# Filler transposes on the tensor engine during the expert dispatch scatter, plus removal of an empty semaphore loop

A Trainium2 kernel in raw Bass, reviewed for correctness before it was run.

## The reference

~~~python
import numpy as np
import jax
import jax.numpy as jnp
def _softmax(x, axis=-1):
    return jax.nn.softmax(x, axis=axis)
def _gelu(x):
    return jax.nn.gelu(x, approximate=True)
def _silu(x):
    return jax.nn.silu(x)
def _sigmoid(x):
    return jax.nn.sigmoid(x)
def _layernorm(x, axis=-1, eps=1e-05):
    m = jnp.mean(x, axis=axis, keepdims=True)
    v = jnp.var(x, axis=axis, keepdims=True)
    return (x - m) / jnp.sqrt(v + eps)
def _scatter_add(tgt, idx, src, axis=0):
    return tgt.at[idx].add(src)
def _segment_sum(src, seg, n):
    return jax.ops.segment_sum(src, seg, n)
kernel_name = 'mk_hybrid_d1_jaxref_r8_bfaee2'
def setup_inputs(seed: int=0):
    np.random.seed(seed)
    _w = jnp.asarray
    def _L0_attn_a_setup():
        import jax, jax.numpy as jnp
        import numpy as np
        B, S, HID, NH = (8, 512, 128, 16)
        D = HID // NH
        LN_EPS = 1e-05
        def _l2norm(a):
            n = jnp.sqrt(jnp.sum(a * a, axis=-1, keepdims=True))
            return a / jnp.maximum(n, 1e-12)
        key = jax.random.key(seed)
        ks = jax.random.split(key, 8)
        s = 0.02
        x = jax.random.normal(ks[0], (B, S, HID), jnp.float32)
        Wq = jax.random.normal(ks[1], (HID, NH * D), jnp.float32) * s
        Wk = jax.random.normal(ks[2], (HID, NH * D), jnp.float32) * s
        Wv = jax.random.normal(ks[3], (HID, NH * D), jnp.float32) * s
        Wbeta = jax.random.normal(ks[4], (HID, NH), jnp.float32) * s
        Wg = jax.random.normal(ks[5], (HID, NH * D), jnp.float32) * s
        Wout = jax.random.normal(ks[6], (NH * D, HID), jnp.float32) * s
        ln_g = jnp.ones((NH * D,), jnp.float32)
        ln_b = jnp.zeros((NH * D,), jnp.float32)
        return {'x': x, 'Wq': Wq, 'Wk': Wk, 'Wv': Wv, 'Wbeta': Wbeta, 'Wg': Wg, 'Wout': Wout, 'ln_g': ln_g, 'ln_b': ln_b}
    _L0_attn_a_in = _L0_attn_a_setup()
    def _L0_attn_b_setup():
        import jax, jax.numpy as jnp
        import numpy as np
        B, N, D = (4, 512, 128)
        H, F = (16, 128)
        HD = D // H
        key = jax.random.key(seed)
        k1, k2, k3, k4, k5 = jax.random.split(key, 5)
        x = jax.random.normal(k1, (B, N, D), dtype=jnp.float32)
        W_qkv = jax.random.normal(k2, (3 * D, D), dtype=jnp.float32) * np.sqrt(2.0 / D)
        proj = jax.random.normal(k3, (H, HD, F), dtype=jnp.float32) / np.sqrt(HD)
        W_out = jax.random.normal(k4, (D, D), dtype=jnp.float32) * np.sqrt(2.0 / D)
        b_out = jnp.zeros((D,), dtype=jnp.float32)
        return {'x': x, 'W_qkv': W_qkv, 'proj': proj, 'W_out': W_out, 'b_out': b_out}
    _L0_attn_b_in = _L0_attn_b_setup()
    def _L0_ffn_setup():
        import jax, jax.numpy as jnp
        import numpy as np
        import math
        N_EXP = 8
        TOP_K = 2
        CAPACITY_FACTOR = 1.25
        def _capacity(num_tokens):
            cap = math.floor(TOP_K * CAPACITY_FACTOR * num_tokens / N_EXP)
            cap += cap % 2
            return int(cap)
        key = jax.random.key(seed)
        k1, k2, k3, k4 = jax.random.split(key, 4)
        B, C, d = (4, 128, 128)
        x = jax.random.normal(k1, (B, C, d), dtype=jnp.float32)
        w_g = jax.random.normal(k2, (d, N_EXP), dtype=jnp.float32) * 0.02
        c_fc = jax.random.normal(k3, (N_EXP, d, 4 * d), dtype=jnp.float32) * 0.02
        c_proj = jax.random.normal(k4, (N_EXP, 4 * d, d), dtype=jnp.float32) * 0.02
        return {'x': x, 'w_g': w_g, 'c_fc': c_fc, 'c_proj': c_proj}
    _L0_ffn_in = _L0_ffn_setup()
    _d = {'L0_attn_a_x': _L0_attn_a_in['x'], 'L0_attn_a_Wq': _L0_attn_a_in['Wq'], 'L0_attn_a_Wk': _L0_attn_a_in['Wk'], 'L0_attn_a_Wv': _L0_attn_a_in['Wv'], 'L0_attn_a_Wbeta': _L0_attn_a_in['Wbeta'], 'L0_attn_a_Wg': _L0_attn_a_in['Wg'], 'L0_attn_a_Wout': _L0_attn_a_in['Wout'], 'L0_attn_a_ln_g': _L0_attn_a_in['ln_g'], 'L0_attn_a_ln_b': _L0_attn_a_in['ln_b'], 'L0_attn_b_W_qkv': _L0_attn_b_in['W_qkv'], 'L0_attn_b_proj': _L0_attn_b_in['proj'], 'L0_attn_b_W_out': _L0_attn_b_in['W_out'], 'L0_attn_b_b_out': _L0_attn_b_in['b_out'], 'L0_ffn_w_g': _L0_ffn_in['w_g'], 'L0_ffn_c_fc': _L0_ffn_in['c_fc'], 'L0_ffn_c_proj': _L0_ffn_in['c_proj']}
    _x0 = _d['L0_attn_a_x']
    _d['L0_attn_a_x'] = jax.random.normal(jax.random.fold_in(jax.random.key(seed), 1), (1, 2048, 128), dtype=_x0.dtype)
    del _x0
    return _d
def reference(L0_attn_a_x, L0_attn_a_Wq, L0_attn_a_Wk, L0_attn_a_Wv, L0_attn_a_Wbeta, L0_attn_a_Wg, L0_attn_a_Wout, L0_attn_a_ln_g, L0_attn_a_ln_b, L0_attn_b_W_qkv, L0_attn_b_proj, L0_attn_b_W_out, L0_attn_b_b_out, L0_ffn_w_g, L0_ffn_c_fc, L0_ffn_c_proj):
    def _L0_attn_a_ref(x, Wq, Wk, Wv, Wbeta, Wg, Wout, ln_g, ln_b):
        import jax, jax.numpy as jnp
        import numpy as np
        B, S, HID, NH = (8, 512, 128, 16)
        D = HID // NH
        LN_EPS = 1e-05
        def _l2norm(a):
            n = jnp.sqrt(jnp.sum(a * a, axis=-1, keepdims=True))
            return a / jnp.maximum(n, 1e-12)
        b, s, _ = x.shape
        nh = Wbeta.shape[1]
        d = Wq.shape[1] // nh
        q = _l2norm((x @ Wq).reshape(b, s, nh, d))
        k = _l2norm((x @ Wk).reshape(b, s, nh, d))
        v = (x @ Wv).reshape(b, s, nh, d)
        beta = jax.nn.sigmoid(x @ Wbeta)
        qT = jnp.moveaxis(q, 1, 0)
        kT = jnp.moveaxis(k, 1, 0)
        vT = jnp.moveaxis(v, 1, 0)
        bT = jnp.moveaxis(beta, 1, 0)
        state0 = jnp.zeros((b, nh, d, d), x.dtype)
        def step(state, inp):
            qt, kt, vt, bt = inp
            kk = kt[..., :, None] * kt[..., None, :]
            bb = bt[..., None, None]
            state = state * (1.0 - bb * kk) + bb * (vt[..., :, None] * kt[..., None, :])
            out_t = jnp.einsum('bhij,bhj->bhi', state, qt)
            return (state, out_t)
        _, outs = jax.lax.scan(step, state0, (qT, kT, vT, bT))
        out = jnp.moveaxis(outs, 0, 1).reshape(b, s, nh * d)
        mu = jnp.mean(out, axis=-1, keepdims=True)
        var = jnp.mean((out - mu) ** 2, axis=-1, keepdims=True)
        out = (out - mu) / jnp.sqrt(var + LN_EPS) * ln_g + ln_b
        out = out * jax.nn.silu(x @ Wg)
        return out @ Wout
    def _L0_attn_b_ref(x, W_qkv, proj, W_out, b_out):
        import jax, jax.numpy as jnp
        import numpy as np
        B, N, D = (4, 512, 128)
        H, F = (16, 128)
        HD = D // H
        b, n, d = x.shape
        qkv = x @ W_qkv.T
        q, k, v = jnp.split(qkv, 3, axis=-1)
        reshp = lambda t: t.reshape(b, n, H, HD).transpose(0, 2, 1, 3)
        q, k, v = (reshp(q), reshp(k), reshp(v))
        q_p = jax.nn.elu(jnp.einsum('bhnd,hdf->bhnf', q, proj)) + 1.0
        k_p = jax.nn.elu(jnp.einsum('bhnd,hdf->bhnf', k, proj)) + 1.0
        kv = jnp.einsum('bhnf,bhnd->bhfd', k_p, v)
        attn = jnp.einsum('bhnf,bhfd->bhnd', q_p, kv)
        k_sum = k_p.sum(axis=2)
        z = 1.0 / (jnp.einsum('bhnf,bhf->bhn', q_p, k_sum) + 1e-08)
        attn = attn * z[..., None]
        attn = attn.transpose(0, 2, 1, 3).reshape(b, n, d)
        return attn @ W_out.T + b_out
    def _L0_ffn_ref(x, w_g, c_fc, c_proj):
        import jax, jax.numpy as jnp
        import numpy as np
        import math
        N_EXP = 8
        TOP_K = 2
        CAPACITY_FACTOR = 1.25
        def _capacity(num_tokens):
            cap = math.floor(TOP_K * CAPACITY_FACTOR * num_tokens / N_EXP)
            cap += cap % 2
            return int(cap)
        B, C, d = x.shape
        T = B * C
        cap = _capacity(T)
        xt = x.reshape(T, d)
        logits = xt @ w_g
        top_v, top_i = jax.lax.top_k(logits, TOP_K)
        full = jnp.full_like(logits, -jnp.inf)
        full = full.at[jnp.arange(T)[:, None], top_i].set(top_v)
        probs = jax.nn.softmax(full, axis=-1)
        exp_mask = jax.nn.one_hot(top_i, N_EXP, dtype=jnp.int32)
        exp_mask = jnp.transpose(exp_mask, (1, 0, 2))
        exp_rank = jnp.cumsum(exp_mask.reshape(TOP_K * T, N_EXP), axis=0) - 1
        exp_rank = exp_rank.reshape(TOP_K, T, N_EXP)
        exp_mask = exp_mask * (exp_rank < cap).astype(jnp.int32)
        exp_rank = jnp.sum(exp_mask * exp_rank, axis=-1)
        exp_weights = exp_mask.astype(x.dtype) * probs[None]
        rank_oh = jax.nn.one_hot(exp_rank, cap, dtype=x.dtype)
        cb_weight = jnp.einsum('kte,ktc->tec', exp_weights, rank_oh)
        sec_mask = (cb_weight != 0).astype(x.dtype)
        exp_batches = jnp.einsum('tec,td->ecd', sec_mask, xt)
        h = jax.nn.gelu(jnp.einsum('ecd,edf->ecf', exp_batches, c_fc), approximate=False)
        exp_out = jnp.einsum('ecf,efd->ecd', h, c_proj)
        out = cb_weight.reshape(T, N_EXP * cap) @ exp_out.reshape(N_EXP * cap, d)
        return out.reshape(B, C, d)
    x = L0_attn_a_x
    x = x + _L0_attn_a_ref(_layernorm(x, axis=-1), L0_attn_a_Wq, L0_attn_a_Wk, L0_attn_a_Wv, L0_attn_a_Wbeta, L0_attn_a_Wg, L0_attn_a_Wout, L0_attn_a_ln_g, L0_attn_a_ln_b)
    x = x + _L0_ffn_ref(_layernorm(x, axis=-1), L0_ffn_w_g, L0_ffn_c_fc, L0_ffn_c_proj)
    x = x + _L0_attn_b_ref(_layernorm(x, axis=-1), L0_attn_b_W_qkv, L0_attn_b_proj, L0_attn_b_W_out, L0_attn_b_b_out)
    x = x + _L0_ffn_ref(_layernorm(x, axis=-1), L0_ffn_w_g, L0_ffn_c_fc, L0_ffn_c_proj)
    return x
_drawn_inputs = setup_inputs
def setup_inputs(seed=0):
    import zlib
    import numpy as np
    out = dict(_drawn_inputs(seed))
    spreads = {'L0_attn_a_ln_g': (1.0, 0.6), 'L0_attn_a_ln_b': (0.0, 2.0), 'L0_attn_b_b_out': (0.0, 0.1)}
    factors = {'L0_attn_a_Wv': 2.799, 'L0_attn_a_Wbeta': 23.841, 'L0_attn_b_proj': 3.14}
    for name, (base, spread) in spreads.items():
        noise = np.random.default_rng([zlib.crc32(name.encode()), seed]).standard_normal(out[name].shape)
        drawn = base * np.exp(spread * noise) if base else spread * noise
        out[name] = jnp.asarray(drawn.astype(out[name].dtype))
    for name, factor in factors.items():
        out[name] = (out[name] * factor).astype(out[name].dtype)
    return out
~~~

## The kernel before

This version passed the check below.

Parts that the change does not touch are left out, as marked.

~~~python
from contextlib import ExitStack
import concourse.bass as bass
from concourse import mybir
F32 = mybir.dt.float32
F32R = mybir.dt.float32r
BF16 = mybir.dt.bfloat16
I32 = mybir.dt.int32
ALU = mybir.AluOpType
ACT = mybir.ActivationFunctionType
AX_X = mybir.AxisListType.X
P = 128
TOK = 2048
D = 128
NT = TOK // P
H = 16
HD = D // H
EPS = 1e-5
BK = 512
NB = TOK // BK
TB = BK // P
QKVB = 3 * D + H
CH = 1024
NCH = TOK // CH
NSTEP = NCH * HD
ND = 4
NE = 8
FF = 4 * D
NF = FF // P
CAP = 640
NS = CAP // P
HALF = CAP // 2
KT = 2 * NT
ROW = D + 1
FAR = 65536.0
NG = 4
GH = H // NG
GR = GH * HD
STK = 3 * GR + 1
F = 128
PAIR = 2 * HD + 2
NK = 2 * NT
NQ = 8 * NB
def program(nc, x, Wq, Wk, Wv, Wbeta, Wg, Wout, ln_g, ln_b, W_qkv, proj, W_out, b_out, w_g, c_fc, c_proj, out):
    ctx = ExitStack()
    def sb(name, shape, dt=F32, stack=None):
        return (stack or ctx).enter_context(nc.sbuf_tensor(name, shape, dt))
    def sem(name):
        return ctx.enter_context(nc.semaphore(name))
    with ctx:
        ps = ctx.enter_context(nc.psum_tensor("ps", [P, 8, BK], F32))
        xres = sb("xres", [P, NT, D])
        xn = sb("xn", [P, NT, D])
        xnT = sb("xnT", [P, TOK])
        ident = sb("ident", [P, P])
        ones_bf = sb("ones_bf", [P, P], BF16)
        before_bf = sb("before_bf", [P, P], BF16)
# ... lines 57 to 73 left out
        slots_x = [nc.dram_tensor(f"slots_x{k}", [NE * CAP, ROW], F32).ap() for k in range(2)]
        chosen_y = nc.dram_tensor("chosen_y", [KT * P, D], F32).ap()
# ... lines 76 to 166 left out
        wT_mm, wT_ready = sem("wT_mm"), sem("wT_ready")
        qkv_mm, raw_ready, sq_ready, sumsq, norm_ready = (
            sem(n) for n in ("qkv_mm", "raw_ready", "sq_ready", "sumsq", "norm_ready"))
        rn_clamped, rn_ready, unit_ready, beta_ready, bk_ready = (
            sem(n) for n in ("rn_clamped", "rn_ready", "unit_ready", "beta_ready", "bk_ready"))
        qkv_turned, hi_ready, lo_ready = sem("qkv_turned"), sem("hi_ready"), sem("lo_ready")
        carry_zero = sem("carry_zero")
        krep_ready, krep_used, krep_out, product_pool, vrep_ready, update_ready = (
            sem(n) for n in ("krep_ready", "krep_used", "krep_out", "product_pool", "vrep_ready", "update_ready"))
        decay_ready, scan_done, read_ready, out_ready, oT_ready = (
            sem(n) for n in ("decay_ready", "scan_done", "read_ready", "out_ready", "oT_ready"))
        o_turned, otok_ready, gate_mm, gate_ready, nT_ready, gated_ready, y_mm = (
            sem(n) for n in ("o_turned", "otok_ready", "gate_mm", "gate_ready", "nT_ready", "gated_ready", "y_mm"))
        xres_a = sem("xres_a")
        logit_mm, logit_ready, route_step, prob_ready = (
            sem(n) for n in ("logit_mm", "logit_ready", "route_step", "prob_ready"))
        chosen_ready, count_mm, index_ready, weight_ready, scattered = (
            sem(n) for n in ("chosen_ready", "count_mm", "index_ready", "weight_ready", "scattered"))
        xe_in = [sem(f"xe_in{i}") for i in range(2)]
        ye_out = [sem(f"ye_out{i}") for i in range(2)]
        xe_turned, xeT_ready, h_mm, h_ready, ye_mm, ye_ready = (
            sem(n) for n in ("xe_turned", "xeT_ready", "h_mm", "h_ready", "ye_mm", "ye_ready"))
        rows_made, y_to_ready = sem("rows_made"), sem("y_to_ready")
        got_in = [sem(f"got_in{c}") for c in range(NB)]
        mix_first = sem("mix_first")
        gap_ready, pstklo_ready = sem("gap_ready"), sem("pstklo_ready")
        mixed = sem("mixed")
        v2_mm, k2_mm, q2_mm, v2_ready = (sem(n) for n in ("v2_mm", "k2_mm", "q2_mm", "v2_ready"))
        khi2_ready, klo2_ready, qhi2_ready, qlo2_ready = (
            sem(n) for n in ("khi2_ready", "klo2_ready", "qhi2_ready", "qlo2_ready"))
        stk_in = [sem(f"stk_in{c}") for c in range(NB)]
        pstk_ready, stk_ones, aug_made, bias_added = (
            sem(n) for n in ("pstk_ready", "stk_ones", "aug_made", "bias_added"))
        f_mm, f_exp, f_ready, kv_mm = (sem(n) for n in ("f_mm", "f_exp", "f_ready", "kv_mm"))
        kv_copied, kv_turned, kvl_ready, at_mm, at_ready = (
            sem(n) for n in ("kv_copied", "kv_turned", "kvl_ready", "at_mm", "at_ready"))
        at_turned, den_ready, rden_ready, att_ready, att_turned, attT_ready, o2_mm, xres_b = (
            sem(n) for n in ("at_turned", "den_ready", "rden_ready", "att_ready", "att_turned",
                             "attT_ready", "o2_mm", "xres_b"))
        stored = sem("stored")
        N_CONST = 6
        block = ctx.enter_context(nc.Block())
        x_t = x.rearrange("a (t p) d -> p (a t) d", p=P)
        out_t = out.rearrange("a (t p) d -> p (a t) d", p=P)
        flat = lambda ap: ap.rearrange("p a b -> p (a b)")
        @block.sync
        def _(sp):
            for c in range(NB):
                sp.dma_start(xres[:, TB * c:TB * c + TB, :], x_t[:, TB * c:TB * c + TB, :]).then_inc(x_in[c], 16)
            for n, w in enumerate((Wq, Wk, Wv)):
                sp.dma_start(wall[:, n * D:(n + 1) * D], w).then_inc(w_in, 16)
            sp.dma_start(wall[:, 3 * D:QKVB], Wbeta).then_inc(w_in, 16)
            sp.dma_start(wnat[:, 0:3, :], W_qkv.rearrange("(n p) d -> p n d", p=P)).then_inc(wnat_in, 16)
            sp.dma_start(wnat[:, 3, :], W_out).then_inc(wnat_in, 16)
            sp.dma_start(wgate[:], Wg).then_inc(w_in, 16)
            sp.dma_start(wout[:], Wout).then_inc(w_in, 16)
            sp.dma_start(lng[:], ln_g.rearrange("(p a) -> p a", a=1)).then_inc(w_in, 16)
            sp.dma_start(lnb[:], ln_b.rearrange("(p a) -> p a", a=1)).then_inc(w_in, 16)
            sp.dma_start(wg_sb[:], w_g).then_inc(w_in, 16)
            sp.dma_start(bout_all[:], b_out.unsqueeze(0).broadcast_to((P, D))).then_inc(w_in, 16)
            sp.dma_start(cproj_sb[:], c_proj.rearrange("e (c p) d -> p e c d", p=P)).then_inc(cproj_in, 16)
            sp.wait_ge(zeroed, 1)
            for k in range(2):
                for e in range(NE):
                    sp.dma_start(slots_x[k][e * CAP:(e + 1) * CAP, :].rearrange("(p s) d -> p (s d)", s=NS),
                                 flat(empty_rows[:])).then_inc(slots_clear, 16)
            for j in range(0, KT, 4):
                sp.dma_start(chosen_y[j * P:(j + 4) * P, :].rearrange("(j p) d -> p j d", p=P),
                             empty_rows[:, 0:4, 0:D]).then_inc(y_clear, 16)
            def experts(k):
                if k == 0:
                    sp.wait_ge(xres_a, NB)
                else:
                    sp.wait_ge(xres_b, NB)
                sp.dma_start(cfc_sb[:], c_fc.rearrange("e d f -> d e f")).then_inc(cfc_in, 16)
                if k == 0:
                    sp.wait_ge(zeroed, 2)
                    for r in range(3):
                        for a_ in range(GH):
                            row = GR * r + HD * a_
                            sp.dma_start(projf[row:row + HD, :, a_ * F:(a_ + 1) * F],
                                         proj.rearrange("(g a) d f -> a d g f", a=GH)[a_]).then_inc(proj_in, 16)
                sp.wait_ge(scattered, 16 * KT * (k + 1))
                for e in range(NE):
                    b = e % 2
                    if e >= 2:
                        sp.wait_ge(xe_turned, k * NE + e - 1)
                        sp.wait_ge(y_to_ready, k * NE + e - 1)
                    sp.dma_start(flat(xe[:, b, :, :]),
                                 slots_x[k][e * CAP:(e + 1) * CAP, :].rearrange("(p s) d -> p (s d)", s=NS)
                                 ).then_inc(xe_in[b], 16)
                for b in range(2):
                    sp.wait_ge(ye_out[b], 16 * NS * (NE // 2) * (k + 1))
                if k == 0:
                    sp.wait_ge(pstklo_ready, 1)
                for c in range(NB):
                    for kk in range(2):
                        j = kk * NT + TB * c
                        sp.dma_start(got[:, j:j + TB, :],
                                     chosen_y[j * P:(j + TB) * P, :].rearrange("(j p) d -> p j d", p=P)
                                     ).then_inc(got_in[c], 16)
            experts(0)
            def stack(c, n):
                for g in range(NG):
                    for r, half in enumerate((0, 1, 0)):
                        sp.dma_start(stk[GR * r:GR * (r + 1), c, g, :].bitcast(F32),
                                     part[GR * g:GR * (g + 1), n, half, c * BK:(c + 1) * BK].bitcast(F32)
                                     ).then_inc(stk_in[c], 16)
            for c in range(NB):
                sp.wait_ge(khi2_ready, c + 1)
                sp.wait_ge(klo2_ready, c + 1)
                stack(c, 0)
            for c in range(NB):
                sp.wait_ge(qhi2_ready, c + 1)
                sp.wait_ge(qlo2_ready, c + 1)
                sp.wait_ge(f_mm, 2 * TB * (c + 1))
                stack(c, 1)
            experts(1)
            sp.wait_ge(mixed, 2 * NT)
            sp.dma_start(out_t, xres[:]).then_inc(stored, 16)
            sp.wait_ge(stored, 16)
        @block.gpsimd
        def _(pool):
            pool.memset(empty_rows[:, :, 0:D], 0.0)
            pool.memset(empty_rows[:, :, D:ROW].bitcast(I32), int(FAR)).then_inc(zeroed, 1)
            for ring, free in (
                               ):
                pool.sem_inc(ring, free)
            pool.memset(ident[:], 0.0)
            pool.memset(before_bf[:], -1.0)
            pool.memset(sel_f[:], 0.0)
            for par in range(2):
                by_head = headsum[:, par, :].rearrange("p (h two) -> p h two", two=2)
                pool.memset(by_head[:, :, par], 1.0)
                pool.memset(by_head[:, :, 1 - par], 0.0)
            pool.memset(ones_bf[:], 1.0)
            pool.memset(eps_col[:], EPS)
            pool.memset(first_tile[:], 1.0)
            for e in range(NE):
                pool.memset(expert_base[:, e, :], float(CAP * e))
                pool.memset(low_first[:, :, e], float(NE - e))
            pool.memset(minus_one[:], -1.0).then_inc(const_made, 1)
            pool.wait_ge(const_made, 1)
            pool.affine_select(out=ident[:], in_=ident[:], compare_op=ALU.not_equal, fill=1.0, base=0,
                               pattern=[[-1, P]], channel_multiplier=1).then_inc(const_made, 1)
            pool.affine_select(out=before_bf[:], in_=before_bf[:], compare_op=ALU.is_ge, fill=0.0, base=0,
                               pattern=[[-1, P]], channel_multiplier=1).then_inc(const_made, 1)
            pool.affine_select(out=sel_f[:].rearrange("p i (h j) -> p i h j", j=HD),
                               in_=sel_f[:].rearrange("p i (h j) -> p i h j", j=HD),
                               compare_op=ALU.not_equal, fill=1.0, base=0,
                               pattern=[[-1, HD], [-HD, H], [0, HD]], channel_multiplier=1).then_inc(sel_made, 1)
            for par in range(2):
                by_head = headsum[:, par, :].rearrange("p (h two) -> p h two", two=2)[:, :, par]
                pool.affine_select(out=by_head, in_=by_head, compare_op=ALU.is_ge, fill=0.0, base=0,
                                   pattern=[[-HD, H]], channel_multiplier=1).then_inc(const_made, 1)
            pool.wait_ge(const_made, 5)
            for par in range(2):
                by_head = headsum[:, par, :].rearrange("p (h two) -> p h two", two=2)[:, :, par]
                pool.affine_select(out=by_head, in_=by_head, compare_op=ALU.is_ge, fill=0.0, base=HD - 1,
                                   pattern=[[HD, H]], channel_multiplier=-1)
            pool.memset(first_tile[:, :, 0:1], 0.0).then_inc(const_made, 1)
            def decay_product(n):
                pool.wait_ge(krep_out, n // 2 + 1)
                if n >= ND:
                    pool.wait_ge(scan_done, n - ND + 1)
                c = n // HD
                pool.tensor_tensor(decay[:, n % ND, :], krep_sb[:], bkT[:, c * CH:(c + 1) * CH],
                                   ALU.mult).then_inc(product_pool, 1)
            def read_product(n):
                c, i = divmod(n, HD)
                pool.wait_ge(scan_done, n + 1)
                if c:
                    pool.wait_ge(out_ready, (c - 1) * 2 + i // 4 + 1)
                pool.tensor_tensor(read[:, i, :], state[:, i, :], qT[:, c * CH:(c + 1) * CH],
                                   ALU.mult).then_inc(read_ready, 1)
            decay_product(1)
            for n in range(0, NSTEP, 2):
                if n:
                    read_product(n - 1)
                read_product(n)
                if n + 3 < NSTEP:
                    decay_product(n + 3)
            read_product(NSTEP - 1)
            def experts(k):
                if k == 0:
                    pool.wait_ge(xres_a, NB)
                else:
                    pool.wait_ge(xres_b, NB)
                if k == 0:
                    pool.memset(projf[:], 0.0).then_inc(zeroed, 1)
                pool.iota(rows_x[:, :, D].bitcast(I32), [[P, KT]], base=0, channel_multiplier=1).then_inc(rows_made, 1)
                pool.wait_ge(rows_made, 3 * (k + 1))
                pool.wait_ge(index_ready, k + 1)
                pool.wait_ge(slots_clear, 16 * NE * 2)
                for j in range(KT):
                    pool.indirect_dma_start(
                        out=slots_x[k], out_offset=bass.IndirectOffsetOnAxis(ap=put_at[:, j:j + 1], axis=0),
                        in_=rows_x[:, j, :], in_offset=None, bounds_check=NE * CAP - 1, oob_is_err=False,
                    ).then_inc(scattered, 16)
                if k == 0:
                    pool.memset(kvl[:], 0.0)
                    for a_ in range(2):
                        pool.memset(vaug[:, :, :, (HD + 1) * a_ + HD:(HD + 1) * (a_ + 1)], 1.0)
                    pool.memset(vaug[:, :, :, PAIR:32], 0.0).then_inc(aug_made, 1)
                    pool.wait_ge(aug_made, 1)
                    pool.memset(pstk[3 * GR:STK, :, :].bitcast(F32), 1.0).then_inc(stk_ones, 1)
                    pool.wait_ge(stk_ones, 1)
                    pool.memset(stk[3 * GR:STK, :, :, :].bitcast(F32), 1.0).then_inc(stk_ones, 1)
                    pool.wait_ge(stk_ones, 2)
                pool.wait_ge(y_clear, 16 * KT // 4)
                for e in range(NE):
                    b = e % 2
                    pool.wait_ge(y_to_ready, k * NE + e + 1)
                    pool.wait_ge(ye_ready, k * NE + e + 1)
                    for i in range(NS):
                        pool.indirect_dma_start(
                            out=chosen_y, out_offset=bass.IndirectOffsetOnAxis(ap=y_to[:, b, i:i + 1], axis=0),
                            in_=ye[:, b, i * D:(i + 1) * D], in_offset=None, bounds_check=KT * P - 1,
                            oob_is_err=False,
                        ).then_inc(ye_out[b], 16)
            experts(0)
            pool.wait_ge(w_in, 16 * 10)
            for t in range(NT):
                pool.wait_ge(ln_out, 3 * NT + t + 1)
                ins = pool.tensor_tensor(xres[:, t, :], xres[:, t, :], bout_all[:], ALU.add)
                if t % TB == TB - 1:
                    ins.then_inc(bias_added, 1)
            experts(1)
        @block.scalar
        def _(act):
            copy = lambda o, i: act.activation(o, i, ACT.Copy)
            def layer_norm(n):
                act.wait_ge(ln_mv, NT * (n + 1))
                act.activation(std[:], mv[:, :, 1], ACT.Sqrt, bias=eps_col[:]).then_inc(ln_std, 1)
            def turned(n):
                for c in range(NB):
                    act.wait_ge(xn_turned, NB * n + c + 1)
                    copy(xnT[:, c * BK:(c + 1) * BK], ps[:, c, :]).then_inc(xnT_ready, 1)
            act.wait_ge(const_made, N_CONST)
            layer_norm(0)
            act.wait_ge(wT_mm, 1)
            for n, w in enumerate((wqT, wkT, wvT, woT)):
                copy(w[:], ps[:, 4, n * D:(n + 1) * D]).then_inc(wT_ready, 1)
            turned(0)
            for c in range(NB):
                for t in range(TB * c, TB * c + TB):
                    act.wait_ge(qkv_mm, t + 1)
                    copy(raw[:, t, :], ps[:, 4 + t % 4, 0:QKVB]).then_inc(raw_ready, 1)
                act.wait_ge(raw_ready, TB * (c + 1))
                act.activation(squares[:, TB * c:TB * c + TB, :], raw[:, TB * c:TB * c + TB, 0:2 * D],
                               ACT.Square).then_inc(sq_ready, 1)
            for c in range(NB):
                act.wait_ge(sumsq, c + 1)
# ... lines 420 to 467 left out
            def experts(k, n):
# ... lines 469 to 471 left out
                for kk in range(2):
                    copy(rows_x[:, kk * NT:(kk + 1) * NT, 0:D], xn[:]).then_inc(rows_made, 1)
                act.wait_ge(gap_ready, k + 1)
                act.activation(prob[:, 0:NT], gap[:], ACT.Sigmoid).then_inc(prob_ready, 1)
# ... lines 476 to 541 left out
        def _(dve):
            def layer_norm(n, src, dst):
# ... lines 544 to 555 left out
                for t in range(NT):
                    dve.tensor_scalar(dst[:, t, :], src[:, t, :], mv[:, t, 0:1], rstd[:, t:t + 1],
                                      ALU.subtract, ALU.mult).then_inc(ln_out, 1)
            layer_norm(0, xres, xn)
            dve.wait_ge(sel_made, 1)
            dve.tensor_copy(sel[:], sel_f[:]).then_inc(sel_made, 1)
# ... lines 562 to 633 left out
            def experts(k, n):
                if k == 0:
                    dve.wait_ge(xres_a, NB)
                else:
                    dve.wait_ge(xres_b, NB)
                    dve.wait_ge(scattered, 16 * KT)
                layer_norm(n, xres, xn)
                def link(ins):
                    steps[0] += 1
# ... lines 643 to 724 left out
            def norm_chunk(c):
# ... lines 726 to 729 left out
                for t in range(TB * c, TB * c + TB):
                    dve.tensor_scalar(xn[:, t, :], xres[:, t, :], mv[:, t, 0:1], rstd[:, t:t + 1],
                                      ALU.subtract, ALU.mult).then_inc(ln_out, 1)
            def low_part(c, n, hi_ready, lo_ready):
# ... lines 734 to 801 left out
            add_b(NB - 1)
            experts(1, 4)
            for c in range(NB):
                mix(1, c)
        @block.tensor
        def _(pe):
            def mm(o, lhsT, rhs, start=True, stop=True, **kw):
                return pe.matmul(o, lhsT, rhs, start=start, stop=stop, **kw)
            def turn(n, base):
                src = otok if n == 1 else xn
                for t in range(NT):
                    pe.wait_ge(ln_out, NT * base + t + 1)
                    ins = pe.transpose(ps[:, t // TB, (t % TB) * P:(t % TB + 1) * P], src[:, t, :], ident[:])
                    if t % TB == TB - 1:
                        ins.then_inc(xn_turned, 1)
            pe.wait_ge(const_made, N_CONST)
            pe.wait_ge(wnat_in, 32)
            for n in range(4):
                ins = pe.transpose(ps[:, 4, n * D:(n + 1) * D], wnat[:, n, :], ident[:])
            ins.then_inc(wT_mm, 1)
            turn(0, 0)
            pe.wait_ge(w_in, 16 * 10)
            pe.wait_ge(wT_ready, 4)
            for t in range(NT):
                pe.wait_ge(xnT_ready, t // TB + 1)
                if t >= 4:
                    pe.wait_ge(raw_ready, t - 3)
                mm(ps[:, 4 + t % 4, 0:QKVB], xnT[:, t * P:(t + 1) * P], wall[:]).then_inc(qkv_mm, 1)
            pe.wait_ge(raw_ready, NT)
            for c in range(NB):
                pe.wait_ge(bk_ready, c + 1)
                if c >= 2:
                    pe.wait_ge(hi_ready, 4 * (c - 1))
                    pe.wait_ge(lo_ready, 2 * (c - 1))
                for n in range(4):
                    for t in range(TB):
                        tile = TB * c + t
                        src = (raw[:, tile, D:2 * D], raw[:, tile, 2 * D:3 * D], raw[:, tile, 0:D], bk[:, tile, :])[n]
                        ins = pe.transpose(ps[:, 4 * (c % 2) + n, t * P:(t + 1) * P], src, ident[:])
                    ins.then_inc(qkv_turned, 1)
            pe.wait_ge(hi_ready, 4 * NB)
            pe.wait_ge(lo_ready, 2 * NB)
            pe.wait_ge(sel_made, 2)
            def repeat(n, bank, hi, lo, done):
                c, i = divmod(n, HD)
                for h in range(2):
                    cols = slice(c * CH + h * BK, c * CH + (h + 1) * BK)
                    mm(ps[:, bank + h, :], sel[:, i, :], hi[:, cols], stop=False)
                    ins = mm(ps[:, bank + h, :], sel[:, i, :], lo[:, cols], start=False)
                ins.then_inc(done, 1)
            def repeat_k(n):
                if n % 2:
                    pe.wait_ge(krep_used, n + 1)
                elif n:
                    pe.wait_ge(krep_out, n // 2)
                repeat(n, 0, khi, klo, krep_ready)
            def repeat_v(n):
                if n >= 2:
                    pe.wait_ge(scan_done, n - 1)
                repeat(n, 2 + 2 * (n % 2), vhi, vlo, vrep_ready)
            def sum_rows(c, par):
                pe.wait_ge(read_ready, c * HD + 4 * par + 4)
                if par == 0 and c:
                    pe.wait_ge(oT_ready, c)
                for h in range(2):
                    for im in range(4):
                        ins = mm(ps[32 * im:32 * im + 32, 6 + h, :], headsum[:, par, :],
                                 read[:, 4 * par + im, h * BK:(h + 1) * BK], start=par == 0, stop=par == 1,
                                 tile_position=(0, 32 * im))
                ins.then_inc(out_ready, 1)
            repeat_k(0)
            repeat_v(0)
            repeat_k(1)
            repeat_v(1)
            repeat_k(2)
            for n in range(0, NSTEP - 2, 2):
                repeat_k(n + 3)
                repeat_v(n + 2)
                if n + 4 < NSTEP:
                    repeat_k(n + 4)
                repeat_v(n + 3)
                if n >= HD and n % HD == 2:
                    sum_rows(n // HD - 1, 1)
                if n % HD == 4:
                    sum_rows(n // HD, 0)
            sum_rows(NCH - 1, 1)
            pe.wait_ge(scan_done, NSTEP)
            pe.wait_ge(oT_ready, NCH)
            for c in range(NB):
                mm(ps[:, 4 + c, :], wgate[:], xnT[:, c * BK:(c + 1) * BK]).then_inc(gate_mm, 1)
            for c in range(NB):
                for t in range(TB):
                    tile = TB * c + t
                    ins = pe.transpose(ps[:, c, t * P:(t + 1) * P], oT[:, tile * P:(tile + 1) * P], ident[:])
                ins.then_inc(o_turned, 1)
            pe.wait_ge(otok_ready, NB)
            turn(1, 1)
            pe.wait_ge(gate_ready, NB)
            for c in range(NB):
                pe.wait_ge(gated_ready, c + 1)
                for t in range(TB):
                    ins = mm(ps[:, 4 + c, t * P:(t + 1) * P], gated[:, (TB * c + t) * P:(TB * c + t + 1) * P], wout[:])
                ins.then_inc(y_mm, 1)
            def experts(k, n):
                turn(n, n)
                if k:
                    pe.wait_ge(ye_ready, k * NE)
                for t in range(NT):
                    pe.wait_ge(xnT_ready, (n - 1 if n < 2 else n - 1) * NB + t // TB + 1)
                    ins = mm(ps[:, 4, t * NE:(t + 1) * NE], xnT[:, t * P:(t + 1) * P], wg_sb[:])
                ins.then_inc(logit_mm, 1)
                pe.wait_ge(chosen_ready, k + 1)
                mm(ps[:, 5, 0:NE * KT], ones_bf[:], chosen_bf[:])
                mm(ps[:, 5, NE * KT:2 * NE * KT], before_bf[:], chosen_bf[:]).then_inc(count_mm, 1)
                pe.wait_ge(cproj_in, 16)
                pe.wait_ge(cfc_in, 16 * (k + 1))
                def turn_in(e):
                    b = e % 2
                    s = k * NE + e
                    pe.wait_ge(xe_in[b], 16 * (s // 2 + 1))
                    if s:
                        pe.wait_ge(xeT_ready, s)
                    for i in range(NS):
                        ins = pe.transpose(ps[:, i // TB, (i % TB) * P:(i % TB + 1) * P], xe[:, b, i, 0:D], ident[:])
                    ins.then_inc(xe_turned, 1)
                turn_in(0)
                for e in range(NE):
                    b = e % 2
                    s = k * NE + e
                    pe.wait_ge(xeT_ready, s + 1)
                    for f in range(NF):
                        if s * NF + f >= 2:
                            pe.wait_ge(h_ready, s * NF + f - 1)
                        for a_ in range(2):
                            ins = mm(ps[:, 2 + 2 * (f % 2) + a_, 0:HALF], cfc_sb[:, e, f * P:(f + 1) * P],
                                     xeT[:, b, a_ * HALF:(a_ + 1) * HALF])
                        ins.then_inc(h_mm, 1)
                    if e + 1 < NE:
                        turn_in(e + 1)
                    if s:
                        pe.wait_ge(ye_ready, s)
                    for i in range(NS):
                        for f in range(NF):
                            if i == 0:
                                pe.wait_ge(h_ready, s * NF + f + 1)
                            ins = mm(ps[:, 6 + i // TB, (i % TB) * P:(i % TB + 1) * P],
                                     hT[:, b, f, i * P:(i + 1) * P], cproj_sb[:, e, f, :],
                                     start=f == 0, stop=f == NF - 1)
                    ins.then_inc(ye_mm, 1)
            experts(0, 2)
            def turn_chunk(c):
                if c >= 2:
                    pe.wait_ge(xnT_ready, 2 * NB + c - 1)
                for t in range(TB * c, TB * c + TB):
                    pe.wait_ge(ln_out, 3 * NT + t + 1)
                    ins = pe.transpose(ps[:, c % 2, (t % TB) * P:(t % TB + 1) * P], xn[:, t, :], ident[:])
                ins.then_inc(xn_turned, 1)
            def project(c):
                cc = slice(c * BK, (c + 1) * BK)
                pe.wait_ge(xnT_ready, 2 * NB + c + 1)
                if c >= 2:
                    pe.wait_ge(v2_ready, c - 1)
                for t in range(TB * c, TB * c + TB):
                    ins = mm(ps[:, 2 + c % 2, (t % TB) * P:(t % TB + 1) * P], xnT[:, t * P:(t + 1) * P], wvT[:])
                ins.then_inc(v2_mm, 1)
                if c >= 2:
                    pe.wait_ge(klo2_ready, c - 1)
                mm(ps[:, 4 + c % 2, :], wkT[:], xnT[:, cc]).then_inc(k2_mm, 1)
                if c >= 2:
                    pe.wait_ge(qlo2_ready, c - 1)
                mm(ps[:, 6 + c % 2, :], wqT[:], xnT[:, cc]).then_inc(q2_mm, 1)
            turn_chunk(0)
            for c in range(NB):
                project(c)
                if c + 1 < NB:
                    turn_chunk(c + 1)
            def key_features(s):
                t, gp = divmod(s, 2)
                c = t // TB
                pe.wait_ge(stk_in[c], 16 * 3 * NG)
                if s >= 3:
                    pe.wait_ge(f_ready, s - 2)
                for gm in range(2):
                    ins = mm(ps[:, 2 * (s % 3) + gm, :], stk[:, c, 2 * gp + gm, (t % TB) * P:(t % TB + 1) * P],
                             pstk[:, 2 * gp + gm, :])
                ins.then_inc(f_mm, 1)
            def two_heads(u):
                gp, j = divmod(u, 4)
                a_, half = divmod(j, 2)
                return [(gp, a_, 2 * half + x) for x in range(2)]
            def query_features(v):
                c, u = divmod(v, 8)
                pe.wait_ge(stk_in[c], 2 * 16 * 3 * NG)
                pe.wait_ge(f_ready, NK + v - 2)
                for x, (gp, a_, cg) in enumerate(two_heads(u)):
                    g, w = divmod(8 * gp + 2 * cg + a_, GH)
                    ins = mm(ps[:, 2 * ((NK + v) % 3) + x, :], pstk[:, g, w * F:(w + 1) * F], stk[:, c, g, :])
                ins.then_inc(f_mm, 1)
            def key_values(s):
                t, gp = divmod(s, 2)
                pe.wait_ge(f_ready, s + 1)
                for cg in range(4):
                    ins = mm(ps[32 * cg:32 * cg + 32, 6 + gp, 0:2 * F], vaug[:, t, 4 * gp + cg, :],
                             feat[:, s % 4, cg * 2 * F:(cg + 1) * 2 * F], start=t == 0, stop=t == NT - 1,
                             tile_position=(0, 32 * cg))
                ins.then_inc(kv_mm, 1)
            pe.wait_ge(stk_ones, 2)
            pe.wait_ge(aug_made, 1)
            pe.wait_ge(pstklo_ready, 1)
            pe.wait_ge(v2_ready, NB)
            pe.wait_ge(klo2_ready, NB)
            for s in range(3):
                key_features(s)
            pe.wait_ge(qlo2_ready, NB)
            for s in range(NK):
                if s + 3 < NK:
                    key_features(s + 3)
                else:
                    query_features(s + 3 - NK)
                key_values(s)
            pe.wait_ge(kv_copied, 1)
            for gp in range(2):
                for a_ in range(2):
                    n = 2 * gp + a_
                    ins = pe.transpose(ps[:, 6, n * P:(n + 1) * P], kv_sb[:, gp, a_ * F:(a_ + 1) * F], ident[:])
            ins.then_inc(kv_turned, 1)
            def attend(v):
                c, u = divmod(v, 8)
                if u == 1 and c:
                    pe.wait_ge(xres_b, c - 1)
                    pe.wait_ge(att_ready, 2 * c - 1)
                if u == 5 and c:
                    pe.wait_ge(attT_ready, c)
                for w in (v - 1, v):
                    for x, (gp, a_, cg) in enumerate(two_heads(w % 8)):
                        ins = mm(ps[32 * cg:32 * cg + 32, 6 + gp, :], kvl[:, gp, a_, cg, :],
                                 feat[:, (NK + w) % 4, x * BK:(x + 1) * BK], start=a_ == 0, stop=a_ == 1,
                                 tile_position=(0, 32 * cg))
                ins.then_inc(at_mm, 1)
            def turn_at(c, gp):
                pe.wait_ge(at_ready, 2 * c + gp + 1)
                for t in range(TB):
                    ins = pe.transpose(ps[:, 6 + gp, t * P:(t + 1) * P], at_sb[:, c % 2, gp, t * P:(t + 1) * P], ident[:])
                ins.then_inc(at_turned, 1)
            def turn_att(c):
                pe.wait_ge(att_ready, 2 * c + 2)
                for t in range(TB):
                    ins = pe.transpose(ps[:, 7, t * P:(t + 1) * P], att[:, c % 2, t, :], ident[:])
                ins.then_inc(att_turned, 1)
            def out_b(c):
                pe.wait_ge(attT_ready, c + 1)
# ... lines 1053 to 1078 left out
_INS = ["L0_attn_a_x", "L0_attn_a_Wq", "L0_attn_a_Wk", "L0_attn_a_Wv", "L0_attn_a_Wbeta", "L0_attn_a_Wg",
        "L0_attn_a_Wout", "L0_attn_a_ln_g", "L0_attn_a_ln_b", "L0_attn_b_W_qkv", "L0_attn_b_proj",
        "L0_attn_b_W_out", "L0_attn_b_b_out", "L0_ffn_w_g", "L0_ffn_c_fc", "L0_ffn_c_proj"]
def kernel(**inputs):
# ... lines 1083 to 1087 left out
    for name in _INS:
        a = np.ascontiguousarray(inputs[name])
        arrays["in_" + name] = a
        args.append(nc.dram_tensor("in_" + name, a.shape, mybir.dt.from_np(a.dtype), kind="ExternalInput").ap())
    out = nc.dram_tensor("out_0", (1, TOK, D), F32, kind="ExternalOutput").ap()
# ... lines 1093 to 1096 left out
~~~

## The change

While the token rows of an expert layer are scattered to DRAM, the tensor engine would sit idle long enough for its clock gate to fall back to half rate. The change fills the end of that gap with dummy transposes of `xn[:, 0, :]` into an unused PSUM bank, paced by the progress of the last eight scatter DMAs, with twenty more to cover the load of the first expert batch. The aim is that the expert matmuls then start on a warm array. An empty loop over ring semaphores in the GpSimd block is also dropped.

~~~diff
--- before.py
+++ after.py
@@ -288,11 +288,8 @@
         @block.gpsimd
         def _(pool):
             pool.memset(empty_rows[:, :, 0:D], 0.0)
             pool.memset(empty_rows[:, :, D:ROW].bitcast(I32), int(FAR)).then_inc(zeroed, 1)
-            for ring, free in (
-                               ):
-                pool.sem_inc(ring, free)
             pool.memset(ident[:], 0.0)
             pool.memset(before_bf[:], -1.0)
             pool.memset(sel_f[:], 0.0)
             for par in range(2):
@@ -923,8 +920,14 @@
                         pe.wait_ge(xeT_ready, s)
                     for i in range(NS):
                         ins = pe.transpose(ps[:, i // TB, (i % TB) * P:(i % TB + 1) * P], xe[:, b, i, 0:D], ident[:])
                     ins.then_inc(xe_turned, 1)
+                for j in range(KT - 8, KT):
+                    pe.wait_ge(scattered, 16 * (k * KT + j + 1))
+                    for _ in range(9):
+                        pe.transpose(ps[:, 6, 0:P], xn[:, 0, :], ident[:])
+                for _ in range(20):
+                    pe.transpose(ps[:, 6, 0:P], xn[:, 0, :], ident[:])
                 turn_in(0)
                 for e in range(NE):
                     b = e % 2
                     s = k * NE + e
~~~

## The check

The check is the build for the chip, then a run in the instruction-level simulator with its race detector on. The run must end, and the outputs must be finite and agree with the reference within bounds. The ways it can end:

A. it passes
B. a data race: two accesses to the same memory (SBUF, PSUM or DRAM) that nothing orders, a PSUM bank conflict among them
C. a semaphore race: a wait that different increments can meet, or an increment or clear that is not ordered with a wait and can change what the wait sees
D. deadlock or hang: instructions wait on each other for ever, whether the build finds the cycle, the simulator stops, or the run times out
E. NaN or inf turns up in an output or on the way
F. wrong values: finite, but they differ from the reference by more than the check allows
G. a read of memory that was never written or still holds another tile's data, or an access out of bounds
H. the build refuses the kernel: no space, an operand or instruction that the hardware rules do not allow, or a check of the builder such as low-precision accumulation
I. the chip stops the program with an error

## The review, before the run

**Removed loop.** `for ring, free in ():` iterates over nothing, so dropping it changes no instruction.

**PSUM bank 6, k = 0.** The fillers write `ps[:, 6, 0:P]`. Earlier users of the bank are the output projection (`4 + c`, c = 2) and older phases. Its consumer feeds `xres_a`. The vector engine waits `xres_a, NB` before the layer norm, and `turn(n, n)` waits on that norm's `ln_out`, so the reads are done.

**PSUM bank 6, k = 1.** The attention readers come before `xres_b`, which the vector engine waits for before layer norm 4. `pe.wait_ge(ye_ready, k * NE)` covers the first expert pass. The logits are in bank 4 and the counts in bank 5, so nothing reads bank 6 during the fillers.

**Bank 6 afterwards.** The next writer is the same engine: the first `ye` matmul with `start=f == 0`, which overwrites. No accumulation group is open across the fillers. Repeated writes to one address stay on one engine. The PSUM page of the Trainium skill says matmuls complete in program order, and the kernel's accumulation groups already rely on this.

**`xn[:, 0, :]`.** It was written before `turn(n, n)`, which waits for `ln_out`. Its next writer is `norm_chunk(0)`, reached through the mix, `got_in`, `ye_out` and `ye_mm`. All of these come after the fillers in tensor-engine order. In pass 1 no later write to `xn` is shown. Input, identity and output are fp32 and 128 by 128, so shapes and dtypes fit.

**Deadlock.** The scatter needs `rows_made`, `index_ready` and `slots_clear`. `index_ready` needs `count_mm`, which is issued before the fillers. `turn_in(0)` already needed the whole scatter through `xe_in`. The largest new wait is 16·(32 + 31 + 1) = 1024, exactly the total of 64 DMAs. No cycle exists.

**`scattered`, the place that deserves least trust.** GpSimd issues 32 indirect DMAs per pass in a bare loop, each `.then_inc(scattered, 16)`, with no completion wait between them. The old waits shown ask only for full totals: `sp.wait_ge(scattered, 16 * KT * (k + 1))` = 512 or 1024, and the vector engine's 512 before pass 1. Pass 1 scatters only after `index_ready` reaches 2, later in vector order than that wait.

The new line is `pe.wait_ge(scattered, 16 * (k * KT + j + 1))` for j = 24 to 31. In pass 0 it waits for 400, 416, …, 496 and then 512; in pass 1 for 912 to 1008 and then 1024. Only the last value of each pass is a total.

At 400, up to 32 DMAs may be in flight. The count can be met by the first 25, by a different 25, or by partial engine increments of more of them. The DMA page of the Trainium skill says completions are not ordered between DMAs, and that a shared semaphore can pass such a wait before the intended DMA has landed. A wait at 400 therefore identifies no set of finished DMAs.

The fillers consume no scattered data, so values would be right. The check still runs a race detector, and a wait on an ambiguous count is a semaphore race whether or not data follows it.

The rest of the kernel avoids this form. `x_in[c]`, `got_in[c]`, `stk_in[c]`, `xe_in[b]` and `ye_out[b]` are split per chunk or buffer. `w_in` and `slots_clear` are awaited at their totals. The first `stk_in[c]` wait (192) is safe because the second `stack` is held back by `f_mm`. No such gate separates the scatter DMAs.

The remaining doubt is whether the detector credits DMAs of one GpSimd queue with completing in order. If it does, the version passes.

**Numerics.** No value that reaches the output changes.

Chances: A 27%, B 5%, C 62%, D 2%, E 0.5%, F 1%, G 1%, H 1%, I 0.5%.

Forecast: C

## The result

The version failed with a semaphore race.

~~~text
SemaphoreRace: PE (I-3220) waits for semaphore $164 scattered >= 400, which can be met by Pool (I-408) (incremented it to 16), Pool (I-411) (incremented it to 32), Pool (I-414) (incremented it to 48), Pool (I-417) (incremented it to 64), Pool (I-420) (incremented it to 80), Pool (I-423) (incremented it to 96), Pool (I-426) (incremented it to 112), Pool (I-429) (incremented it to 128), Pool (I-432) (incremented it to 144), Pool (I-435) (incremented it to 160), Pool (I-438) (incremented it to 176), Pool (I-441) (incremented it to 192), Pool (I-444) (incremented it to 208), Pool (I-447) (incremented it to 224), Pool (I-450) (incremented it to 240), Pool (I-453) (incremented it to 256), Pool (I-456) (incremented it to 272), Pool (I-459) (incremented it to 288), Pool (I-462) (incremented it to 304), Pool (I-465) (incremented it to 320), Pool (I-468) (incremented it to 336), Pool (I-471) (incremented it to 352), Pool (I-474) (incremented it to 368), Pool (I-477) (incremented it to 384), Pool (I-480) (incremented it to 400) and also by Pool (I-429) (incremented it to 128), Pool (I-432) (incremented it to 144), Pool (I-435) (incremented it to 160), Pool (I-438) (incremented it to 176), Pool (I-441) (incremented it to 192), Pool (I-444) (incremented it to 208), Pool (I-447) (incremented i [cut]
~~~

## The repair

A later version passed the same check. Against the failing version:

~~~diff
--- before.py
+++ after.py
@@ -176,18 +176,19 @@
         decay_ready, scan_done, read_ready, out_ready, oT_ready = (
             sem(n) for n in ("decay_ready", "scan_done", "read_ready", "out_ready", "oT_ready"))
         o_turned, otok_ready, gate_mm, gate_ready, nT_ready, gated_ready, y_mm = (
             sem(n) for n in ("o_turned", "otok_ready", "gate_mm", "gate_ready", "nT_ready", "gated_ready", "y_mm"))
         xres_a = sem("xres_a")
         logit_mm, logit_ready, route_step, prob_ready = (
             sem(n) for n in ("logit_mm", "logit_ready", "route_step", "prob_ready"))
         chosen_ready, count_mm, index_ready, weight_ready, scattered = (
             sem(n) for n in ("chosen_ready", "count_mm", "index_ready", "weight_ready", "scattered"))
+        scatter_issued = sem("scatter_issued")
         xe_in = [sem(f"xe_in{i}") for i in range(2)]
         ye_out = [sem(f"ye_out{i}") for i in range(2)]
         xe_turned, xeT_ready, h_mm, h_ready, ye_mm, ye_ready = (
             sem(n) for n in ("xe_turned", "xeT_ready", "h_mm", "h_ready", "ye_mm", "ye_ready"))
         rows_made, y_to_ready = sem("rows_made"), sem("y_to_ready")
         got_in = [sem(f"got_in{c}") for c in range(NB)]
         mix_first = sem("mix_first")
         gap_ready, pstklo_ready = sem("gap_ready"), sem("pstklo_ready")
         mixed = sem("mixed")
@@ -354,18 +355,20 @@
                 pool.iota(rows_x[:, :, D].bitcast(I32), [[P, KT]], base=0, channel_multiplier=1).then_inc(rows_made, 1)
                 pool.wait_ge(rows_made, 3 * (k + 1))
                 pool.wait_ge(index_ready, k + 1)
                 pool.wait_ge(slots_clear, 16 * NE * 2)
                 for j in range(KT):
                     pool.indirect_dma_start(
                         out=slots_x[k], out_offset=bass.IndirectOffsetOnAxis(ap=put_at[:, j:j + 1], axis=0),
                         in_=rows_x[:, j, :], in_offset=None, bounds_check=NE * CAP - 1, oob_is_err=False,
                     ).then_inc(scattered, 16)
+                    if j >= KT - 8:
+                        pool.sem_inc(scatter_issued, 1)
                 if k == 0:
                     pool.memset(kvl[:], 0.0)
                     for a_ in range(2):
                         pool.memset(vaug[:, :, :, (HD + 1) * a_ + HD:(HD + 1) * (a_ + 1)], 1.0)
                     pool.memset(vaug[:, :, :, PAIR:32], 0.0).then_inc(aug_made, 1)
                     pool.wait_ge(aug_made, 1)
                     pool.memset(pstk[3 * GR:STK, :, :].bitcast(F32), 1.0).then_inc(stk_ones, 1)
                     pool.wait_ge(stk_ones, 1)
                     pool.memset(stk[3 * GR:STK, :, :, :].bitcast(F32), 1.0).then_inc(stk_ones, 1)
@@ -916,19 +919,19 @@
                     b = e % 2
                     s = k * NE + e
                     pe.wait_ge(xe_in[b], 16 * (s // 2 + 1))
                     if s:
                         pe.wait_ge(xeT_ready, s)
                     for i in range(NS):
                         ins = pe.transpose(ps[:, i // TB, (i % TB) * P:(i % TB + 1) * P], xe[:, b, i, 0:D], ident[:])
                     ins.then_inc(xe_turned, 1)
                 for j in range(KT - 8, KT):
-                    pe.wait_ge(scattered, 16 * (k * KT + j + 1))
+                    pe.wait_ge(scatter_issued, 8 * k + j - KT + 9)
                     for _ in range(9):
                         pe.transpose(ps[:, 6, 0:P], xn[:, 0, :], ident[:])
                 for _ in range(20):
                     pe.transpose(ps[:, 6, 0:P], xn[:, 0, :], ident[:])
                 turn_in(0)
                 for e in range(NE):
                     b = e % 2
                     s = k * NE + e
                     pe.wait_ge(xeT_ready, s + 1)
~~~

## Which parts matter

Each of these was run through the same check:

- only the part of the repair at lines 185 to 185 (from `xe_in = [sem(f"xe_in{i}") for i in range(2)]`) of the failing version: failed with a semaphore race, as before
- the repair without its part at lines 363 to 363 (from `if k == 0:`) of the failing version: deadlocked ("DeadlockException: Deadlock detected! / simulate(): machine quiescent with 53 timeline(s) still parked — deadlock: /   core 0 I-1121: parked on SemWait { wait: SyncWait { sync_type: semaphore, id: 172, ant_name: Some("h_mm"), wait_mode: sem_ge_imm, wait_value: Some(1), wait_reg: None }, receive_overhead_ns: 8 }")
- the repair without its part at lines 925 to 925 (from `pe.wait_ge(scattered, 16 * (k * KT + j + 1))`) of the failing version: failed with a semaphore race, as before

## Why

**The fault.** Each pass of `experts(k)` on GpSimd issues KT = 32 indirect DMAs in a bare loop, each with `.then_inc(scattered, 16)`. No instruction between them waits for an earlier one to finish. The change makes the tensor engine wait inside that stream: `pe.wait_ge(scattered, 16 * (k * KT + j + 1))` for j from KT - 8 to KT - 1.

In pass 0 those waits are for 400, 416 and so on to 512. The first has k = 0 and j = 24, so it asks for 16 · 25 = 400.

**The message, counted out.** The first list runs from I-408 ("incremented it to 16") to I-480 ("incremented it to 400") in steps of three. That is (480 − 408) / 3 + 1 = 25 DMAs, trips j = 0 to 24.

The second list begins at I-429. Since (429 − 408) / 3 = 7, that is trip j = 7. Trips 7 to 31 are also 25 DMAs and also make 400. The printed list is cut, so its end is inferred from this count.

All 32 DMAs can be in flight, so two different sets meet the wait, and the tensor engine cannot tell which DMAs have finished. The older waits in the printed code, such as `sp.wait_ge(scattered, 16 * KT * (k + 1))`, ask for 512 or 1024. These are the totals issued so far, which only all the DMAs together can reach.

**The repair.** It adds a semaphore, `scatter_issued`. GpSimd raises it with `pool.sem_inc(scatter_issued, 1)` after issuing each of the last eight DMAs of a pass. The tensor engine then waits for `8 * k + j - KT + 9`, which is 1 to 8 in pass 0 and 9 to 16 in pass 1.

All increments come from one instruction stream, one at a time, so value v is reached by the v-th increment and by no other. This removes the ambiguous wait; it does not merely hide it. The meaning changes from "some DMAs landed" to "this DMA was issued". That is enough for pacing, because the fillers read only `xn[:, 0, :]` and `ident`. The waits that guard the scattered rows keep their full totals.

**What the runs of parts decide.**
- With only the declaration, the race remains.
- Without the tensor-engine line, the race remains, because the old wait on `scattered` is still there.
- Without the GpSimd increment, the kernel deadlocks.

In that deadlock the order on the tensor engine is: the filler waits, then `turn_in(0)`, then the matmuls that increment `h_mm`. Nothing raises `scatter_issued`, so the engine stops at the filler wait for 1. The reported instruction, parked on `h_mm` ≥ 1, waits for a matmul that stands after that point. It is a follower of the hang, not its source.

So the GpSimd increment and the tensor-engine wait are both needed, and both use the declaration.

**Unrelated lines.** The deleted empty loop stays deleted in the passing version. The nine and twenty transposes into bank 6 also stay unchanged, so neither they nor their operands were at fault.

**Not settled.** The printed part of the message names one wait. Whether 416 to 496 in pass 0 and 912 to 1008 in pass 1 would be reported in turn was not run, though the same arithmetic applies. Separate semaphores for the last DMAs were not run either.

## On a chip

Wrong results or a hang are not expected on a chip from this wait: by the code the fillers use no scattered data, nothing reads their output, the total always passes 400, and the consumers still wait for full totals. Only the pacing of the fillers could shift. The Trainium skill's page "DMA: Bandwidth & Descriptors" says a shared semaphore can reach such a count before the intended DMA has landed, so the same wait in front of real data could do harm; no run on a chip is shown.

## The review in hindsight

The review was right, and named the line, the semaphore and the value that the tool reported. The deciding step was: "At 400, up to 32 DMAs may be in flight. The count can be met by the first 25, by a different 25, or by partial engine increments of more of them." It came from comparing the new partial counts with the older waits shown, which ask only for 512 and 1024.

The second useful step was to separate data from counting: "The fillers consume no scattered data, so values would be right", yet the wait is still a semaphore race. That kept the forecast away from wrong values and from a data race.

Its one open doubt was whether the detector treats DMAs of one GpSimd queue as completing in order. The message closes this for the wait it names: the second list starts at the eighth DMA, so no such order is credited among these increments of `scattered`. The printed code could not settle that. The findings on bank 6, `xn` and the removed loop agree with the later version, which keeps all three and passes.

## What to carry to other kernels

When a change adds a wait on an existing DMA semaphore, count how many increments can be in flight and ask whether another subset of them reaches the same number. Where many DMAs share one semaphore with no wait between them, a wait below the total that can have been issued names no particular DMA, even if they come from one queue in program order. If the wait is only for pacing, count issues with a separate semaphore raised in order by the issuing engine, and leave the data waits at their totals. An ambiguous wait fails the check even when no data depends on it.
